# Second FFN's result gather: plain gathers into reused row buffers with Vector-engine adds for batches 3 to 7, and paced late scatters

A Trainium2 kernel in raw Bass, reviewed for correctness before it was run.

## The reference

~~~python
import numpy as np
import jax
import jax.numpy as jnp
def _softmax(x, axis=-1):
    return jax.nn.softmax(x, axis=axis)
def _gelu(x):
    return jax.nn.gelu(x, approximate=True)
def _silu(x):
    return jax.nn.silu(x)
def _sigmoid(x):
    return jax.nn.sigmoid(x)
def _layernorm(x, axis=-1, eps=1e-05):
    m = jnp.mean(x, axis=axis, keepdims=True)
    v = jnp.var(x, axis=axis, keepdims=True)
    return (x - m) / jnp.sqrt(v + eps)
def _scatter_add(tgt, idx, src, axis=0):
    return tgt.at[idx].add(src)
def _segment_sum(src, seg, n):
    return jax.ops.segment_sum(src, seg, n)
kernel_name = 'mk_hybrid_d1_jaxref_r8_9f4598'
def setup_inputs(seed: int=0):
    np.random.seed(seed)
    _w = jnp.asarray
    def _L0_attn_a_setup():
        import jax, jax.numpy as jnp
        import numpy as np
        import math
        N_EMBD = 128
        N_HEAD = 16
        HEAD_DIM = N_EMBD // N_HEAD
        BLOCK_SIZE = 256
        ROPE_BASE = 10000.0
        B, T = (4, 256)
        def _rope_cache(n_pos):
            theta = 1.0 / ROPE_BASE ** (jnp.arange(0, HEAD_DIM, 2, dtype=jnp.float32) / HEAD_DIM)
            idx_theta = jnp.arange(n_pos, dtype=jnp.float32)[:, None] * theta[None, :]
            return (jnp.cos(idx_theta), jnp.sin(idx_theta))
        def _apply_rope(x):
            cos, sin = _rope_cache(x.shape[1])
            cos = cos[None, :, None, :]
            sin = sin[None, :, None, :]
            xs = x.reshape(*x.shape[:-1], HEAD_DIM // 2, 2)
            x0, x1 = (xs[..., 0], xs[..., 1])
            out = jnp.stack([x0 * cos - x1 * sin, x1 * cos + x0 * sin], axis=-1)
            return out.reshape(x.shape)
        key = jax.random.key(seed)
        ks = jax.random.split(key, 5)
        x = jax.random.normal(ks[0], (B, T, N_EMBD), dtype=jnp.float32)
        s1 = 1.0 / math.sqrt(N_EMBD)
        W_attn = jax.random.uniform(ks[1], (N_EMBD, 3 * N_EMBD), jnp.float32, -s1, s1)
        b_attn = jax.random.uniform(ks[2], (3 * N_EMBD,), jnp.float32, -s1, s1)
        W_proj = jax.random.uniform(ks[3], (N_EMBD, N_EMBD), jnp.float32, -s1, s1)
        b_proj = jax.random.uniform(ks[4], (N_EMBD,), jnp.float32, -s1, s1)
        return {'x': x, 'W_attn': W_attn, 'b_attn': b_attn, 'W_proj': W_proj, 'b_proj': b_proj}
    _L0_attn_a_in = _L0_attn_a_setup()
    def _L0_attn_b_setup():
        import jax, jax.numpy as jnp
        import numpy as np
        ATT_WIDTH = 64
        def _band_mask(T, width, dtype):
            lower = width // 2
            upper = (width - 1) // 2
            i = jnp.arange(T)[:, None]
            j = jnp.arange(T)[None, :]
            keep = (i - j <= lower) & (j - i <= upper)
            return keep.astype(dtype)
        key = jax.random.key(seed)
        k1, k2, k3, k4 = jax.random.split(key, 4)
        B, T, H, D = (8, 256, 128, 128)
        scale = 1.0 / np.sqrt(H)
        return {'inputs': jax.random.normal(k1, (B, T, H), dtype=jnp.float32), 'WQ': jax.random.normal(k2, (H, D), dtype=jnp.float32) * scale, 'WK': jax.random.normal(k3, (H, D), dtype=jnp.float32) * scale, 'WV': jax.random.normal(k4, (H, D), dtype=jnp.float32) * scale}
    _L0_attn_b_in = _L0_attn_b_setup()
    def _L0_ffn_setup():
        import jax, jax.numpy as jnp
        import numpy as np
        N_HEADS = 4
        key = jax.random.key(seed)
        k1, k2, k3, k4 = jax.random.split(key, 4)
        dmodel, n_experts, expert_size = (128, 64, 128)
        B, S = (4, 256)
        x = jax.random.normal(k1, (B, S, dmodel), dtype=jnp.float32)
        expert_sel = jax.random.normal(k2, (n_experts, dmodel), dtype=jnp.float32) * dmodel ** (-0.5)
        keys = jax.random.normal(k3, (n_experts, dmodel, expert_size), dtype=jnp.float32) * dmodel ** (-0.5)
        values = jax.random.normal(k4, (n_experts, expert_size, dmodel), dtype=jnp.float32) * (n_experts * expert_size) ** (-0.5)
        return {'x': x, 'expert_sel': expert_sel, 'keys': keys, 'values': values}
    _L0_ffn_in = _L0_ffn_setup()
    _d = {'L0_attn_a_x': _L0_attn_a_in['x'], 'L0_attn_a_W_attn': _L0_attn_a_in['W_attn'], 'L0_attn_a_b_attn': _L0_attn_a_in['b_attn'], 'L0_attn_a_W_proj': _L0_attn_a_in['W_proj'], 'L0_attn_a_b_proj': _L0_attn_a_in['b_proj'], 'L0_attn_b_WQ': _L0_attn_b_in['WQ'], 'L0_attn_b_WK': _L0_attn_b_in['WK'], 'L0_attn_b_WV': _L0_attn_b_in['WV'], 'L0_ffn_expert_sel': _L0_ffn_in['expert_sel'], 'L0_ffn_keys': _L0_ffn_in['keys'], 'L0_ffn_values': _L0_ffn_in['values']}
    _x0 = _d['L0_attn_a_x']
    _d['L0_attn_a_x'] = jax.random.normal(jax.random.fold_in(jax.random.key(seed), 1), (8, 512, 128), dtype=_x0.dtype)
    del _x0
    return _d
def reference(L0_attn_a_x, L0_attn_a_W_attn, L0_attn_a_b_attn, L0_attn_a_W_proj, L0_attn_a_b_proj, L0_attn_b_WQ, L0_attn_b_WK, L0_attn_b_WV, L0_ffn_expert_sel, L0_ffn_keys, L0_ffn_values):
    def _L0_attn_a_ref(x, W_attn, b_attn, W_proj, b_proj):
        import jax, jax.numpy as jnp
        import numpy as np
        import math
        N_EMBD = 128
        N_HEAD = 16
        HEAD_DIM = N_EMBD // N_HEAD
        BLOCK_SIZE = 256
        ROPE_BASE = 10000.0
        B, T = (4, 256)
        def _rope_cache(n_pos):
            theta = 1.0 / ROPE_BASE ** (jnp.arange(0, HEAD_DIM, 2, dtype=jnp.float32) / HEAD_DIM)
            idx_theta = jnp.arange(n_pos, dtype=jnp.float32)[:, None] * theta[None, :]
            return (jnp.cos(idx_theta), jnp.sin(idx_theta))
        def _apply_rope(x):
            cos, sin = _rope_cache(x.shape[1])
            cos = cos[None, :, None, :]
            sin = sin[None, :, None, :]
            xs = x.reshape(*x.shape[:-1], HEAD_DIM // 2, 2)
            x0, x1 = (xs[..., 0], xs[..., 1])
            out = jnp.stack([x0 * cos - x1 * sin, x1 * cos + x0 * sin], axis=-1)
            return out.reshape(x.shape)
        Bx, Tx, C = x.shape
        qkv = jnp.einsum('btc,cd->btd', x, W_attn) + b_attn
        q, k, v = jnp.split(qkv, 3, axis=2)
        q = q.reshape(Bx, Tx, N_HEAD, HEAD_DIM).transpose(0, 2, 1, 3)
        k = k.reshape(Bx, Tx, N_HEAD, HEAD_DIM).transpose(0, 2, 1, 3)
        v = v.reshape(Bx, Tx, N_HEAD, HEAD_DIM).transpose(0, 2, 1, 3)
        q = _apply_rope(q)
        k = _apply_rope(k)
        scale = 1.0 / math.sqrt(HEAD_DIM)
        att = jnp.einsum('bhqd,bhkd->bhqk', q, k) * scale
        causal = jnp.tril(jnp.ones((Tx, Tx), dtype=bool))
        att = jnp.where(causal[None, None], att, -jnp.inf)
        att = jax.nn.softmax(att, axis=-1)
        y = jnp.einsum('bhqk,bhkd->bhqd', att, v)
        y = y.transpose(0, 2, 1, 3).reshape(Bx, Tx, C)
        return jnp.einsum('btc,cd->btd', y, W_proj) + b_proj
    def _L0_attn_b_ref(inputs, WQ, WK, WV):
        import jax, jax.numpy as jnp
        import numpy as np
        ATT_WIDTH = 64
        def _band_mask(T, width, dtype):
            lower = width // 2
            upper = (width - 1) // 2
            i = jnp.arange(T)[:, None]
            j = jnp.arange(T)[None, :]
            keep = (i - j <= lower) & (j - i <= upper)
            return keep.astype(dtype)
        B, T, H = inputs.shape
        D = WQ.shape[1]
        scale = jnp.asarray(D, inputs.dtype) ** 0.5
        q = jnp.einsum('bth,hd->btd', inputs, WQ)
        k = jnp.einsum('bth,hd->btd', inputs, WK)
        v = jnp.einsum('bth,hd->btd', inputs, WV)
        score = jnp.einsum('bqd,bkd->bqk', q, k) / scale
        local = _band_mask(T, ATT_WIDTH, score.dtype)
        score = score * local[None, :, :]
        attn = jax.nn.softmax(score, axis=-1)
        return jnp.einsum('bqk,bkd->bqd', attn, v)
    def _L0_ffn_ref(x, expert_sel, keys, values):
        import jax, jax.numpy as jnp
        import numpy as np
        N_HEADS = 4
        B, S, d = x.shape
        n_experts = keys.shape[0]
        xf = x.reshape(-1, d)
        N = xf.shape[0]
        logits = xf @ expert_sel.T
        sel = jax.nn.sigmoid(logits)
        sel_val, sel_idx = jax.lax.top_k(sel, N_HEADS)
        gates = jnp.zeros((N, n_experts), dtype=x.dtype)
        gates = gates.at[jnp.arange(N)[:, None], sel_idx].set(sel_val)
        h = jnp.einsum('nd,kde->nke', xf, keys)
        scores = jax.nn.relu(h) * gates[:, :, None]
        out = jnp.einsum('nke,kev->nv', scores, values)
        return out.reshape(B, S, -1)
    x = L0_attn_a_x
    x = x + _L0_attn_a_ref(_layernorm(x, axis=-1), L0_attn_a_W_attn, L0_attn_a_b_attn, L0_attn_a_W_proj, L0_attn_a_b_proj)
    x = x + _L0_ffn_ref(_layernorm(x, axis=-1), L0_ffn_expert_sel, L0_ffn_keys, L0_ffn_values)
    x = x + _L0_attn_b_ref(_layernorm(x, axis=-1), L0_attn_b_WQ, L0_attn_b_WK, L0_attn_b_WV)
    x = x + _L0_ffn_ref(_layernorm(x, axis=-1), L0_ffn_expert_sel, L0_ffn_keys, L0_ffn_values)
    return x
_drawn_inputs = setup_inputs
def setup_inputs(seed=0):
    import zlib
    import numpy as np
    out = dict(_drawn_inputs(seed))
    spreads = {}
    factors = {}
    for name, (base, spread) in spreads.items():
        noise = np.random.default_rng([zlib.crc32(name.encode()), seed]).standard_normal(out[name].shape)
        drawn = base * np.exp(spread * noise) if base else spread * noise
        out[name] = jnp.asarray(drawn.astype(out[name].dtype))
    for name, factor in factors.items():
        out[name] = (out[name] * factor).astype(out[name].dtype)
    return out
~~~

## The kernel before

This version passed the check below.

Parts that the change does not touch are left out, as marked.

~~~python
from contextlib import ExitStack
from collections import deque
from itertools import count, zip_longest
import concourse.bass as bass
from concourse import mybir
F32 = mybir.dt.float32
BF16 = mybir.dt.bfloat16
I32 = mybir.dt.int32
U32 = mybir.dt.uint32
ALU = mybir.AluOpType
ACT = mybir.ActivationFunctionType
AX = mybir.AxisListType
ENG = mybir.EngineType
P = 128
B, T, C = 8, 512, 128
TT = T // P
NT = B * TT
NH, HD = 16, 8
NP = NH // 2
NE, TOPK = 64, 4
ROWS = B * T * TOPK
HALF = B // 2
PAGES = 128
assert PAGES * P >= ROWS // 2 + NE * (P - 1)
G = 4
U = 6
GROUPS = PAGES // G
STEPS = GROUPS + 2
AHEAD = 5
FILLS = 16
LANES = 4
FLIGHT = 3
MAGIC = 12582912.0
ROOT_BITS = float(0x5F3759DF)
ROOT_STEPS = 3
EPS = 1e-5
SCALE_A = float(HD) ** -0.5
SCALE_B = float(C) ** -0.5
NEG = -1e30
JOBS = [
    (0, 1, "XT", 2), (0, 4, "Q", 2),
    (1, 0, "MROW1", 0), (1, 2, "K", 2), (1, 4, "RK", -2),
    (2, 1, "Y0", -1), (2, 3, "Y1", -1),
    (3, 0, "Y2", -1), (3, 2, "Y3", -1), (3, 4, "YT", -1),
    (4, 1, "PJ", -1), (4, 4, "TB", -2), (5, 0, "MROW0", 1),
    (5, 1, "V", 1),
    (6, 4, "NT", -1), (7, 1, "LG", -1),
]
SLOT_US = 0.8
FIRST_IT, LAST_IT = -3, B + 2
def there_is(name, b):
    return 0 <= b < B and (name != "TB" or b % HALF == HALF - 1)
def job_numbers():
    n, out = 0, {}
    for it in range(FIRST_IT, LAST_IT + 1):
        for _, _, name, off in JOBS:
            if there_is(name, it + off):
                out[name, it + off] = n
                n += 1
    return out
BJOBS = [(1, "S01", 0), (3, "S23", 0), (5, "NT", -1), (6, "LG", -1), (7, "P01", 0), (1, "P23", 0), (3, "XT", 1), (5, "O", 0),
         (6, "Q", 1), (7, "K", 1), (1, "RK", -1), (3, "V", 1), (5, "VO", 1), (6, "TB", -1)]
LAST_IT_B = B + 1
WIN = 192
OUTSIDE = T - WIN
PLACES = 14
BESIDE = {(0, 1): {-1: (10,) + 8 * (1,) + 5 * (0,), 0: PLACES * (1,), 1: 2 * (1,) + 12 * (0,)},
          (1, 0): {6: (0, 0, 0, 0, 0, 0, 1, 1, 1, 1, 1, 1, 1, 0), 7: (1, 0, 1, 1, 0, 1, 1, 1, 1, 0, 1, 0, 1, 0),
                   8: (1, 1, 1, 1, 1, 1, 0, 1, 0, 1, 1, 1, 0, 1)}}
def steps_beside(it, place):
    out = []
    for part, table in BESIDE.items():
        before = sum(n for i in table for p, n in enumerate(table[i]) if (i, p) < (it, place))
        if it in table:
            out += [part + (s,) for s in range(before, min(STEPS, before + table[it][place]))]
    return out
def e_depth(layer, half):
    return 1 if (layer, half) in BESIDE else 2
def bank_numbers():
    n, out = [0] * 8, {}
    for it in range(-1, LAST_IT_B + 1):
        for bank, name, off in BJOBS:
            if there_is(name, it + off):
                out[name, it + off] = bank, n[bank]
                n[bank] += 1
    return out
QK_UNITS = [(1, ((3, 0),)), (0, ((3, 0),)), (1, ((2, 0), (0, 384))), (0, ((2, 0), (0, 384)))]
MASKED = [(384, 512), (384, 512), (256, 512), (256, 512)]
KQ_UNITS = [(0, ((0, 0),)), (1, ((0, 0),)), (0, ((1, 0), (3, 384))), (1, ((1, 0), (3, 384)))]
PROB_AT = (0, 1024, 512, 1536, 2048)
def group_number(layer, half, s):
    return GROUPS * (2 * layer + half) + s
def uses(n, u):
    return (n - u + U - 1) // U
def transfer_order():
    out = [("scatter", 0, b) for b in range(B)] + [("gather", 0, 0), ("gather", 0, 1)]
    for b in range(-1, LAST_IT_B + 1):
        far, late = b + 3, b - 2
        if b <= 1:
            out.append(("gather", 0, far))
        if 0 <= late < B:
            out.append(("scatter", 1, late))
        if 1 < b < B - 3:
            out.append(("gather", 0, far))
    return out + [("gather", 1, b) for b in range(B)]
def landed_count(kind, layer, b):
    return 16 * TT * TOPK // LANES * (transfer_order().index((kind, layer, b)) + 1)
def early_steps(it, k):
    j = 8 * (it - B) + k - 3
    return [s for s in (2 * j, 2 * j + 1) if 0 <= s < STEPS]
def e_bank(first, layer, half, n):
    return first + (n % 2 if e_depth(layer, half) == 2 else 0)
# ... lines 113 to 116 left out
def build(nc, x_d, w_d, bcol_d, wproj_d, bproj_d, trig_row_d, trig_col_d, wqkv_b_d, esel_d, keys_d, values_d, out_d):
    job = job_numbers()
    bjob = bank_numbers()
    with ExitStack() as ctx:
        def sb(name, shape, dt=F32):
            return ctx.enter_context(nc.sbuf_tensor(name, shape, dt))
        def sem(name):
            return ctx.enter_context(nc.semaphore(name))
        qd = nc.dram_tensor("q_parts", [2, NH, 64, T], BF16).ap()
        kd = nc.dram_tensor("k_parts", [2, NH, 64, T], BF16).ap()
        md = nc.dram_tensor("max_rows", [4, 32, T], BF16).ap()
        sorted_d = [nc.dram_tensor(f"sorted_rows{h}", [PAGES * P, C], F32).ap() for h in range(2)]
        result_d = [[nc.dram_tensor(f"result_rows{l}_{h}", [PAGES * P, C], F32).ap() for h in range(2)] for l in range(2)]
# ... lines 130 to 225 left out
        destf = sb("dest_f", [P, TT * TOPK])
        dest = sb("dest", [P, NT * TOPK], I32)
        tile_e = sb("tile_experts", [1, 2 * PAGES], I32)
        ytf = yts[:, :, :, :].rearrange("p b g n -> p (b g) n")
        xs_a = sb("x_scaled", [P, TT * TOPK, C])
        xs_b = vaug[:, :, :, :, :].rearrange("p b t h (a d) -> p b (t h a d)", a=1).rearrange("p b (n c) -> p b n c", c=C)
        probw = ytf[:, 0:4, :].rearrange("p (b a) (r n) -> p b (a r) n", b=2, r=2)
        va, vb = (ytf[:, 4, :], ytf[:, 5, :]), (ytf[0:65, 6, :], ytf[0:65, 7, :])
# ... lines 234 to 244 left out
        ps = ctx.enter_context(nc.psum_tensor("ps", [P, 8, 512], F32))
# ... lines 246 to 287 left out
        dest_seq = sem("dest_seq")
        landed = [sem(f"landed{i}") for i in range(LANES)]
        zeros_made = sem("zeros_made")
        filled = [sem(f"rows_filled{h}") for h in range(2)]
        done_out = sem("done_out")
        bank_ready = [sem(f"bank_ready{i}") for i in range(8)]
        bank_free = [sem(f"bank_free{i}") for i in range(8)]
        own_seq = sem("own_seq")
        band_made = sem("band_made")
        ew_in = sem("expert_weights_in")
        x_in = [sem(f"x_in{i}") for i in range(U)]
        t1_ready, t1_done = sem("t1_ready"), sem("t1_done")
        h_ready, h_done = sem("h_ready"), sem("h_done")
        ktile_done = sem("ktile_done")
        y_ready, y_done = sem("y_ready"), sem("y_done")
        y_sent = [sem(f"y_sent{i}") for i in range(U)]
        scaled = sem("scaled")
        ln2 = sem("ln2")
        ln3 = sem("ln3")
        rstd2 = sem("rstd2")
        rstd3 = sem("rstd3")
        root_seq = sem("root_seq")
        strip_seq = sem("strip_seq")
        sum_seq = sem("sum_seq")
        nrow_done = sem("nrow_done")
        expb_done = sem("expb_done")
        rinv_done = sem("rinv_done")
        NCONST = 10
        NCONSTV = 7
        NPOS = 16
        BANDS = 6
        def scatter_chunk(it, k):
            return (it - 2, k - 5) if k >= 5 else (it - 3, k + 3)
        def scaled_rows(layer, b):
            return xs_b[:, b % 2] if layer else xs_a
        def evacuated(name, b):
            bank, n = bjob[name, b]
            return bank_free[bank], n + 1
        def apart(layer, expert_step):
            table = BESIDE.get((layer, 1 - layer), {})
            for s in range(sum(sum(places) for places in table.values()), STEPS):
                expert_step(layer, 1 - layer, s)
        def table_made(layer, half):
            b = HALF * half + HALF - 1
            return evacuated("TB", b) if layer else (misc_free, job["TB", b] + 1)
        def column_of(engine, half, page):
            at = PAGES * half + page
            return nc.values_load_multi_w_load_instructions(tile_e[0:1, at:at + G], (engine,), min_val=0, max_val=C * (NE - 1),
                                  skip_runtime_bounds_check_because="the page table holds columns of experts")[1]
        block = ctx.enter_context(nc.Block())
        @block.sync
        def _(sp):
# ... lines 340 to 354 left out
            def write_parts(b):
# ... lines 356 to 359 left out
                def write(part, q_rows, k_rows):
                    for d, n, rows in ((qd, 0, q_rows), (kd, 1, k_rows)):
                        for gi in rows:
                            sp.dma_start(d[par, :, 8 * gi:8 * gi + 8, :], part[:, n, :]).then_inc(parts_out, 16)
                sp.wait_ge(act_split, 4 * b + 2)
# ... lines 365 to 378 left out
            def max_rows(g):
                name = ("MROW1" if g % 2 else "MROW0", g // 2)
                s = g % 4
                sp.wait_ge(misc_free, job[name] + 1)
# ... lines 383 to 416 left out
            def expert_rows(layer, half):
                for lane in landed:
                    sp.wait_ge(lane, landed_count("scatter", layer, HALF * half + HALF - 1))
                if (layer, half) == (0, 0):
                    sp.wait_ge(pv_done, 4 * B)
                for s in range(GROUPS + AHEAD):
                    if s < GROUPS:
                        n = group_number(layer, half, s)
                        if n >= U:
                            sp.wait_ge(t1_ready, n - U + 1)
                        sp.dma_start(xin[:, G * (n % U):G * (n % U) + G, :],
                                     sorted_d[half].rearrange("(n g p) c -> n p g c", g=G, p=P)[s]).then_inc(x_in[n % U], 16)
                    if s >= AHEAD:
                        n = group_number(layer, half, s - AHEAD)
                        sp.wait_ge(y_done, n + 1)
                        sp.dma_start(result_d[layer][half].rearrange("(n g p) c -> n p g c", g=G, p=P)[s - AHEAD],
                                     yout[:, G * (n % U):G * (n % U) + G, :]).then_inc(y_sent[n % U], 16)
            for layer in range(2):
                for half in range(2):
                    expert_rows(layer, half)
            for b in range(B):
                for lane in landed:
                    sp.wait_ge(lane, landed_count("gather", 1, b))
                sp.dma_start(out_d.rearrange("(t p) c -> p t c", p=P)[:, TT * b:TT * b + TT, :],
                             x[:, TT * b:TT * b + TT, :]).then_inc(done_out, 16)
            sp.wait_ge(done_out, 16 * B)
        @block.tensor
        def _(pe):
            def begin(name, b):
                n = job[name, b]
                if n:
                    pe.wait_ge(misc_free, n)
            def scores_kq(pr, u):
                g, p = pr // 4, pr % 4
                s = g % 4
                if p == 0 and u == 0:
                    pe.wait_ge(mrow_landed[s], 32 * (g // 4 + 1))
                v = 5 * pr + u
                if v >= 2:
                    pe.wait_ge(exp_done, v - 1)
                def block(hb, pair, j, at):
                    rows, n = slice(64 * hb, 64 * hb + 64), T - P * j
                    return pe.matmul(ps[:, v % 2, at:at + n], kk[rows, s, pair, P * j:P * j + P], qs[rows, s, pair, P * j:T],
                                     start=True, stop=True)
                if u == 4:
                    yield block(p % 2, p - p % 2, 2, 0)
                    yield block(p % 2, p - p % 2 + 1, 2, 256).then_inc(s2_ready, 1)
                else:
                    hb, blocks = KQ_UNITS[u]
                    for n, (j, at) in enumerate(blocks):
# ... lines 467 to 470 left out
            def scores_qk(pr, u):
# ... lines 472 to 479 left out
                def block(hb, pair, i, lo, hi, at, first):
                    rows = slice(64 * hb, 64 * hb + 64)
                    return pe.matmul(bank[:, at:at + hi - lo], qs[rows, s, pair, P * i:P * i + P], kk[rows, s, pair, lo:hi],
                                     start=first, stop=False)
                if u == 4:
# ... lines 485 to 488 left out
                    lo, hi = P, 3 * P
                else:
                    hb, blocks = QK_UNITS[u]
                    for order, (i, at) in enumerate(blocks):
                        yield block(hb, p, i, 0, P * (i + 1), at, order == 0)
                    lo, hi = MASKED[u]
                rows, a = slice(64 * hb, 64 * hb + 64), (hi - lo) // P
                if n == 0:
                    pe.wait_ge(swapped, 7)
                masked = bank[:, lo:hi].rearrange("p (a n) -> p a n", a=a)
                low, high = ((identb, maskneg), (swapb, maskswap)) if hb == 0 else ((swapb, maskswap), (identb, maskneg))
                yield pe.matmul(masked, low[0][rows, :], low[1][rows, 0:a, :], start=False, stop=False)
                yield pe.matmul(masked[:, :, 64:P], high[0][rows, :], high[1][rows, 0:a, 64:P],
                                start=False, stop=True).then_inc(s1_ready, 1)
            def scores(kq, qk):
                for _ in zip_longest(qk, kq):
                    pass
            def values(grp, j):
                b = grp // 4
                if j == 0:
                    pe.wait_ge(sel_done, 2 * grp + 2)
                    pe.wait_ge(misc_free, job["V", b] + 1)
                    if grp:
                        pe.wait_ge(pv_evac, grp)
                    else:
                        pe.wait_ge(rotated, 14)
                for q in range(4):
                    hb = q % 2
                    r, at = (hb, 2048 + 256 * (q // 2)) if j == 2 else (q // 2, 1024 * hb + {0: 0, 1: 512, 3: 896}[j])
                    mm = pe.matmul(ps[32 * q:32 * q + 32, 6, P * j:T],
                                   vaug[:, b % 2, j, 4 * (grp % 4) + q, :],
# ... lines 520 to 541 left out
            def run(name, b):
# ... lines 543 to 548 left out
                elif name in ("XT", "NT", "YT"):
                    src = {"XT": xn0, "NT": xn1, "YT": ytok}[name]
                    if name != "YT":
                        pe.wait_ge(xn0_done if name == "XT" else xn1_done, TT * b + TT)
                    if name == "NT":
                        src = xn1[:, b % 2]
# ... lines 555 to 638 left out
            def attention_b(name, b):
# ... lines 640 to 689 left out
                elif name[0] == "P":
                    pe.wait_ge(expb_done, 2 * b + (1 if name == "P01" else 2))
                    for t in (int(name[1]), int(name[2])):
                        for j in range(2):
# ... lines 694 to 743 left out
        def _(act):
# ... lines 745 to 753 left out
            def scale(layer, b, some):
                xn, rows = xn1[:, b % 2], scaled_rows(layer, b)
                for n in some:
# ... lines 757 to 760 left out
                    else:
                        act.wait_ge(landed[n % LANES], landed_count("scatter", layer, b - 1 - layer) - 16 * (TT - 1 - t))
                    nc.scalar.activation(rows[:, n, :], xn[:, t, :], ACT.Copy,
                                         scale=top[:, TT * b + t, c:c + 1]).then_inc(scaled, 1)
# ... lines 765 to 949 left out
        def _(dve):
            def take(name, b):
                dve.wait_ge(misc_ready, job[name, b] + 1)
            def ln_stats(src, st, mv, rs, b, seq, each=13, applied=None):
                for t in range(TT):
                    nc.vector.bn_stats(st[:, t, :], src[:, t, :]).then_inc(seq, 1)
# ... lines 956 to 963 left out
                dve.wait_ge(seq, each * b + 8)
                nc.vector.tensor_scalar(rs[:, :], mv[:, :, 1], EPS, None, ALU.add).then_inc(seq, 1)
                yield 0.3
            def ln_apply(src, mv, rs, dst, b, seq, rstd):
# ... lines 968 to 974 left out
            def inverse_root(rs, b, seq, rstd):
# ... lines 976 to 979 left out
                for i in range(ROOT_STEPS):
# ... lines 981 to 987 left out
                    nc.vector.scalar_tensor_tensor(out=(rs if last else guess)[:, :], in0=slope[:, :], scalar=1.5, in1=guess[:, :],
                                                   op0=ALU.add, op1=ALU.mult).then_inc(rstd if last else root_seq, 1)
            def maxima(pr, u):
                p = pr % 4
# ... lines 992 to 1005 left out
            def max_parts(g):
# ... lines 1007 to 1010 left out
                if g:
                    dve.wait_ge(misc_ready, job["MROW0" if g % 2 else "MROW1", (g - 1) // 2] + 1)
                nc.vector.tensor_scalar(mcut[:, 0, :, 0], mblock[:, :, 3], -1.0, None, ALU.mult).then_inc(mrow_seq, 1)
                yield 0.6
                dve.wait_ge(mrow_seq, q + 1)
                nc.vector.tensor_scalar(mcut[:, 1:, :, 0], mx[:, 1:, :], -1.0, None, ALU.mult).then_inc(mrow_seq, 1)
                yield 0.4
                for i in range(2):
# ... lines 1019 to 1049 left out
            def choose(b, exp_done_sem, exp_done_n):
# ... lines 1051 to 1066 left out
                dve.wait_ge(top_seq, q + 9)
                nc.vector.tensor_copy(idxf[:, :, :], idx8[:, :, 0:TOPK]).then_inc(top_seq, 1)
                yield 0.7
                nc.vector.reciprocal(best[:, :, :], best[:, :, :]).then_inc(top_seq, 1)
                dve.wait_ge(top_seq, q + 11)
                nc.vector.tensor_scalar(top[:, TT * (b % B):TT * (b % B) + TT, :], best[:, :, :], -1.0, None, ALU.mult).then_inc(top_seq, 1)
                yield 0.8
                if b:
# ... lines 1075 to 1080 left out
            def positions(b, bank, ready, ready_n, free, free_n):
# ... lines 1082 to 1104 left out
                dve.wait_ge(pos_seq, v + 5)
                nc.vector.tensor_scalar(near_pages[:, :], part_pages[:, :], MAGIC, None, ALU.add).then_inc(pos_seq, 1)
                yield 0.3
                dve.wait_ge(pos_seq, v + 6)
                nc.vector.tensor_scalar(pages[:, q, :], near_pages[:, :], -MAGIC, None, ALU.add).then_inc(pos_seq, 1)
                yield 0.3
                dve.wait_ge(pos_seq, v + 7)
# ... lines 1112 to 1116 left out
                dve.wait_ge(pos_seq, v + 9)
                nc.vector.tensor_scalar(ends[:, h, :], upto[:, :], taken, None, ALU.add).then_inc(pos_seq, 1)
                yield 0.3
                dve.wait_ge(pos_seq, v + 10)
# ... lines 1121 to 1136 left out
            def owners(b):
                layer, half = b // B, b % B // HALF
                q = 5 * (2 * layer + half)
                dve.wait_ge(pos_seq, NPOS * (b + 1))
                nc.vector.tensor_scalar(owned[:, :, :], ends[:, :, :], page_no[:, 0:1], None, ALU.is_le).then_inc(own_seq, 1)
                yield 0.4
                dve.wait_ge(own_seq, q + 1)
# ... lines 1144 to 1154 left out
            def page_columns(b, bank, free):
                at = PAGES * (b % B // HALF)
                nc.vector.tensor_scalar(tile_e[0:1, at:at + PAGES], bank[0:1, 0:PAGES], float(C), None, ALU.mult).then_inc(free, 1)
            def position_products(b):
                dve.wait_ge(pos_seq, NPOS * (b + 1))
                if b:
                    dve.wait_ge(dest_seq, 2 * b)
                nc.vector.tensor_tensor(prods[1], oh[:, :, :, :],
                                        rpos[:, :, :].unsqueeze(2).broadcast_to([P, TT, TOPK, NE]), ALU.mult).then_inc(prod_done, 1)
            def destinations(b):
                dve.wait_ge(prod_done, b + 1)
# ... lines 1166 to 1170 left out
                dve.wait_ge(dest_seq, 2 * b + 1)
                nc.vector.tensor_copy(dest[:, 16 * (b % B):16 * (b % B) + 16], destf[:, :]).then_inc(dest_seq, 1)
                yield 0.7
            def expert_step(layer, half, s):
                if (layer, half, s) == (0, 0, 0):
                    dve.wait_ge(pv_done, 4 * B)
                if s < GROUPS:
                    n = group_number(layer, half, s)
                    dve.wait_ge(t1_ready, n + 1)
                    if n >= 2:
                        dve.wait_ge(h_ready, n - 1)
                    nc.vector.tensor_copy(xtt[:, n % 2, :], ps[:, e_bank(0, layer, half, n), :]).then_inc(t1_done, 1)
                if 1 <= s <= GROUPS:
                    n = group_number(layer, half, s - 1)
                    dve.wait_ge(h_ready, n + 1)
                    if n >= 2:
                        dve.wait_ge(y_ready, n - 1)
                    nc.vector.tensor_scalar(hidt[:, n % 2, :], ps[:, e_bank(2, layer, half, n), :], 0.0, None, ALU.max).then_inc(h_done, 1)
            nc.vector.memset(czero, 0.0).then_inc(consts_v, 1)
            nc.vector.memset(cone, 1.0).then_inc(consts_v, 1)
            nc.vector.memset(mhalf[:, :], -0.5).then_inc(consts_v, 1)
            nc.vector.memset(none_yet[:, :], 0.0).then_inc(consts_v, 1)
            nc.vector.memset(mcut[:, :, :, 3], 0.0).then_inc(consts_v, 1)
            nc.vector.memset(vaug[:, :, :, :, HD + 1:32], 0.0).then_inc(consts_v, 1)
            nc.vector.memset(vaug[:, :, :, :, HD:HD + 1], 1.0).then_inc(consts_v, 1)
            dve.wait_ge(consts, NCONST)
            dve.wait_ge(in_x, 16)
            waiting = deque()
            def finish(*works):
                for work in works:
                    for _ in work:
                        pass
            def advance(work, n):
                for _ in range(n):
                    next(work)
            def between_maxima(us):
                while waiting and us > 0:
                    took = next(waiting[0], None)
                    if took is None:
                        waiting.popleft()
                    else:
                        us -= took
            def route(b):
                yield from choose(b, misc_free, job["LG", b] + 1)
            parts_work = route_work = place_work = owner_work = stats1_work = stats0_work = send_work = ()
            for it, k in slots():
                pr = 8 * it + k + NP
                post, last, nxt = it - 1, it - 2, it + 3
                for u in range(5):
# ... lines 1220 to 1229 left out
                    if at == (1, 4) and 0 <= last < B:
                        place_work = positions(last, misc, misc_ready, job["RK", last] + 1, misc_free, job["RK", last] + 1)
                        next(place_work)
                        waiting.append(place_work)
                        if there_is("TB", last):
# ... lines 1235 to 1271 left out
                    if at == (7, 2) and 0 <= post < B:
                        route_work = route(post)
                        waiting.append(route_work)
                    between_maxima(SLOT_US if 0 <= pr < B * NP else 99.0)
                for s in early_steps(it, k):
                    expert_step(0, 0, s)
            def bank_take(name, b):
                bank, n = bjob[name, b]
                dve.wait_ge(bank_ready[bank], n + 1)
                return ps[:, bank, :], bank_free[bank]
            def score_rows(b):
                for pair in ("S01", "S23"):
# ... lines 1284 to 1291 left out
                dve.wait_ge(*evacuated("S23", b))
                nc.vector.tensor_scalar(nrow[:, b % 2, :], rowmax[:, b % 2, :], -SCALE_B, None, ALU.mult).then_inc(nrow_done, 1)
            def score_out(b):
                dve.wait_ge(expb_done, 2 * b + 2)
# ... lines 1296 to 1315 left out
                dve.wait_ge(*evacuated("XT", b))
                nc.vector.tensor_reduce(strips[:, 0:8], xnt[:, b % 2, 0:T].rearrange("p (s n) -> p s n", s=8), AX.X,
                                        ALU.add).then_inc(strip_seq, 1)
                dve.wait_ge(strip_seq, q + 1)
                nc.vector.tensor_copy(strips[:, 8:16], strips[:, 0:8]).then_inc(strip_seq, 1)
                dve.wait_ge(strip_seq, q + 2)
                nc.vector.tensor_tensor(pairs[:, :], strips[:, 0:15], strips[:, 1:16], ALU.add).then_inc(strip_seq, 1)
                dve.wait_ge(strip_seq, q + 3)
                nc.vector.tensor_tensor(four[:, :], pairs[:, 4:11:2], pairs[:, 6:13:2], ALU.add).then_inc(strip_seq, 1)
                dve.wait_ge(strip_seq, q + 4)
                if b:
                    bank, n = bjob["VO", b - 1]
                    dve.wait_ge(bank_ready[bank], n + 1)
                nc.vector.tensor_tensor(outside[:, :], four[:, :], strips[:, 3:10:2], ALU.add).then_inc(strip_seq, 1)
            def combined_stats(b):
                for lane in landed:
                    dve.wait_ge(lane, landed_count("gather", 0, b))
                finish(ln_stats(x[:, TT * b:TT * b + TT, :], st0, mv0, rs0, b, ln2))
                inverse_root(rs0, b, ln2, rstd2)
            def beside(it, place):
                for step in steps_beside(it, place):
                    expert_step(*step)
            apart(0, expert_step)
            dve.wait_ge(band_made, BANDS)
            for b in range(-1, LAST_IT_B + 1):
                r, nxt = b - 1, b + 1
                attend, route, prepare = 0 <= b < B, 0 <= r < B, nxt < B
                if attend:
                    score_rows(b)
                beside(b, 0)
                if route:
                    dve.wait_ge(scaled, 16 * (B + r - 1))
# ... lines 1348 to 1384 left out
                if route:
                    finish(place_rows)
                    if there_is("TB", r):
                        finish(owners(B + r))
                beside(b, 12)
                if route:
                    position_products(B + r)
                    finish(destinations(B + r))
                    if there_is("TB", r):
                        o, free = bank_take("TB", r)
                        page_columns(B + r, o, free)
                beside(b, 13)
            apart(1, expert_step)
            for s in range(STEPS):
                expert_step(1, 1, s)
        @block.gpsimd
        def _(pool):
            g = nc.gpsimd
            g.memset(ident[:, :], 0.0).then_inc(consts, 1)
            g.memset(maskneg[:, :, :], 0.0).then_inc(consts, 1)
            g.memset(onesb[:, :], 1.0).then_inc(consts, 1)
            g.memset(zeros, 0.0).then_inc(zeros_made, 1)
            g.memset(ones_f[:, :], 1.0).then_inc(consts, 1)
            g.iota(iota_e[:, :], pattern=[[1, NE]], base=0, channel_multiplier=0,
                   allow_small_or_imprecise_dtypes=True).then_inc(consts, 1)
            g.iota(page_no[:, :], pattern=[[1, 1]], base=0, channel_multiplier=1,
                   allow_small_or_imprecise_dtypes=True).then_inc(consts, 1)
            pool.wait_ge(consts, 6)
            g.affine_select(out=ident[:, :], in_=ident[:, :], compare_op=ALU.not_equal, fill=1.0, base=0,
                            pattern=[[-1, P]], channel_multiplier=1).then_inc(consts, 1)
            g.affine_select(out=maskneg[:, :, :], in_=maskneg[:, :, :], compare_op=ALU.is_ge, fill=NEG, base=0,
# ... lines 1416 to 1420 left out
            g.memset(wbb[:, 0:5 * P], 0.0).then_inc(swapped, 1)
            pool.wait_ge(swapped, 1)
            g.affine_select(out=swapb, in_=swapb, compare_op=ALU.not_equal, fill=1.0, base=64,
                            pattern=[[-1, P]], channel_multiplier=1).then_inc(swapped, 1)
            g.affine_select(out=maskswap, in_=maskswap, compare_op=ALU.is_ge, fill=NEG, base=64,
                            pattern=[[0, 2], [-1, P]], channel_multiplier=1).then_inc(swapped, 1)
            g.affine_select(out=upper, in_=upper, compare_op=ALU.is_ge, fill=NEG, base=-64,
                            pattern=[[0, 2], [-1, P]], channel_multiplier=1).then_inc(swapped, 1)
            pool.wait_ge(swapped, 4)
            g.affine_select(out=swapb, in_=swapb, compare_op=ALU.not_equal, fill=1.0, base=-64,
                            pattern=[[-1, P]], channel_multiplier=1).then_inc(swapped, 1)
            g.affine_select(out=upper, in_=upper, compare_op=ALU.is_ge, fill=0.0, base=-64,
                            pattern=[[0, 2], [0, P]], channel_multiplier=1).then_inc(swapped, 1)
            pool.wait_ge(swapped, 6)
            g.tensor_tensor(maskswap, maskswap, upper, ALU.add).then_inc(swapped, 1)
            transfers = count()
            def next_lane():
                n = next(transfers)
                if n >= FLIGHT:
                    pool.wait_ge(landed[(n - FLIGHT) % LANES], 16 * ((n - FLIGHT) // LANES + 1))
                return landed[n % LANES]
            def scatter(layer, b, n):
                lane = next_lane()
                pool.wait_ge(scaled, 16 * (B * layer + b) + n + 1)
                g.indirect_dma_start(sorted_d[b // HALF][:, :], bass.IndirectOffsetOnAxis(dest[:, 16 * b + n:16 * b + n + 1], 0),
                                     scaled_rows(layer, b)[:, n, :], None).then_inc(lane, 16)
            def gather(layer, b):
                if b % HALF == 0:
                    for u in range(U):
                        pool.wait_ge(y_sent[u], 16 * uses(group_number(layer, b // HALF, GROUPS), u))
                for c in range(TOPK):
                    for t in range(TT):
                        lane = next_lane()
                        at = 16 * b + TOPK * t + c
                        g.indirect_dma_start(x[:, TT * b + t, :], None, result_d[layer][b // HALF][:, :],
                                             bass.IndirectOffsetOnAxis(dest[:, at:at + 1], 0), compute_op=ALU.add).then_inc(lane, 16)
            def norm(b, mv, rs, rstd, dst, done):
                pool.wait_ge(rstd, b + 1)
                for t in range(TT):
                    g.tensor_scalar(dst[:, t, :], x[:, TT * b + t, :], mv[:, t, 0:1], rs[:, t:t + 1],
                                    ALU.subtract, ALU.mult).then_inc(done, 1)
            pool.wait_ge(consts_v, NCONSTV)
            for it, k in slots():
                if k == 5 and 0 <= it - 1 < B:
                    b = it - 1
                    pool.wait_ge(ln1, 9 * b + 9)
                    g.tensor_tensor(rs1[:, :], rs1[:, :], mhalf[:, :], ALU.pow).then_inc(rstd1, 1)
                    if b >= 2:
                        pool.wait_ge(scaled, 16 * (b - 1))
                    norm(b, mv1, rs1, rstd1, xn1[:, b % 2], xn1_done)
                if k == 6 and 0 <= it + 3 < B:
# ... lines 1472 to 1489 left out
                if 0 <= b < B:
                    if k == 0:
                        pool.wait_ge(xn0_done, TT * b + TT)
                        if b == 0:
                            pool.wait_ge(rotated, 14)
                        xb = x[:, TT * b:TT * b + TT, :]
                        g.tensor_tensor(xb, xb, bproj[:, :].unsqueeze(1).broadcast_to([P, TT, C]), ALU.add).then_inc(xb_done, 1)
                    if k == 2:
                        for n in range(2):
# ... lines 1499 to 1505 left out
                if 0 <= b < B:
                    if k == 3:
# ... lines 1508 to 1510 left out
                        g.tensor_tensor(prods[0], oh[:, :, :, :],
                                        rpos[:, :, :].unsqueeze(2).broadcast_to([P, TT, TOPK, NE]), ALU.mult).then_inc(prod_done, 1)
                b, c = scatter_chunk(it, k)
                if 0 <= b < B:
                    if c == 0:
                        if b % HALF == 0:
                            pool.wait_ge(filled[b // HALF], 16 * FILLS // 2)
                        pool.wait_ge(dest_seq, 2 * b + 2)
                    for n in (2 * c, 2 * c + 1):
# ... lines 1520 to 1530 left out
            pool.wait_ge(band_made, 4)
            g.memset(band[:, 0, 0:32], 0.0).then_inc(band_made, 1)
            g.memset(band[:, 2, 160:WIN], 0.0).then_inc(band_made, 1)
            gather(0, 0)
            gather(0, 1)
            for b in range(-1, LAST_IT_B + 1):
                far, late = b + 3, b - 2
                if b <= 1:
                    gather(0, far)
                if 0 <= late < B:
                    pool.wait_ge(dest_seq, 2 * (B + late) + 2)
                    pool.wait_ge(ln3, 13 * late + 13)
                    pool.wait_ge(t1_ready, GROUPS * (late // HALF + 1))
                    for n in range(TT * TOPK):
                        scatter(1, late, n)
                if 1 < b < B - 3:
                    gather(0, far)
            for b in range(B):
                gather(1, b)
def kernel(**inputs):
    import numpy as np
    import concourse.bacc as bacc
    from concourse.bass_utils import run_bass_kernel_spmd
    a = {k: np.ascontiguousarray(v) for k, v in inputs.items()}
    swap = np.arange(C) ^ 1
    wa, ba = a["L0_attn_a_W_attn"], a["L0_attn_a_b_attn"]
    theta = (1.0 / np.float32(10000.0) ** (np.arange(0, HD, 2, dtype=np.float32) / np.float32(HD))).astype(np.float32)
    angle = (np.arange(C) // HD).astype(np.float32) * theta[(np.arange(C) % HD) // 2]
    sign = np.where(np.arange(C) % 2 == 0, -1.0, 1.0).astype(np.float32)
    trig = np.stack([np.cos(angle), np.sin(angle) * sign]).astype(np.float32)
    arrays = {
# ... lines 1562 to 1575 left out
    args = [nc.dram_tensor(k, v.shape, F32, kind="ExternalInput").ap() for k, v in arrays.items()]
    out = nc.dram_tensor("out", (B * T, C), F32, kind="ExternalOutput").ap()
    build(nc, *args, out)
    r = run_bass_kernel_spmd(nc, [arrays], core_ids=[0])
    return r.results[0]["out"].reshape(B, T, C)
~~~

## The change

For the last five batches of the second FFN, the expert results are no longer accumulated into `x` by the gathering DMAs. They are gathered plainly into three row buffers that are idle by then (`xs_a` and the two halves of `xs_b`), and the Vector engine adds the four chosen-expert parts to `x` one after another. A new semaphore `added` orders the adds, the reuse of the buffers and the output store. The scatters of batches 5 to 7 are also spaced out by small Pool memsets of the first attention's weight tile, counted by `rested`.

~~~diff
--- before.py
+++ after.py
@@ -29,8 +29,10 @@
 AHEAD = 5
 FILLS = 16
 LANES = 4
 FLIGHT = 3
+PLAIN = tuple((1, b) for b in range(3, B))
+PACED_FROM = 5
 MAGIC = 12582912.0
 ROOT_BITS = float(0x5F3759DF)
 ROOT_STEPS = 3
 EPS = 1e-5
@@ -301,8 +303,10 @@
         ktile_done = sem("ktile_done")
         y_ready, y_done = sem("y_ready"), sem("y_done")
         y_sent = [sem(f"y_sent{i}") for i in range(U)]
         scaled = sem("scaled")
+        rested = sem("rested")
+        added = sem("added")
         ln2 = sem("ln2")
         ln3 = sem("ln3")
         rstd2 = sem("rstd2")
         rstd3 = sem("rstd3")
@@ -319,8 +323,17 @@
         def scatter_chunk(it, k):
             return (it - 2, k - 5) if k >= 5 else (it - 3, k + 3)
         def scaled_rows(layer, b):
             return xs_b[:, b % 2] if layer else xs_a
+        gather_buffers = (xs_a, xs_b[:, 0], xs_b[:, 1])
+        def gather_buffer(layer, b):
+            return b % 3 if layer else 0
+        def gathered_rows(layer, b):
+            return gather_buffers[gather_buffer(layer, b)]
+        def last_reader(layer, b):
+            mine = PLAIN.index((layer, b))
+            earlier = [n for n in range(mine) if gather_buffer(*PLAIN[n]) == gather_buffer(layer, b)]
+            return TOPK * (earlier[-1] + 1) if earlier else 0
         def evacuated(name, b):
             bank, n = bjob[name, b]
             return bank_free[bank], n + 1
         def apart(layer, expert_step):
@@ -434,10 +447,13 @@
             for layer in range(2):
                 for half in range(2):
                     expert_rows(layer, half)
             for b in range(B):
-                for lane in landed:
-                    sp.wait_ge(lane, landed_count("gather", 1, b))
+                if (1, b) not in PLAIN:
+                    for lane in landed:
+                        sp.wait_ge(lane, landed_count("gather", 1, b))
+                else:
+                    sp.wait_ge(added, TOPK * (PLAIN.index((1, b)) + 1))
                 sp.dma_start(out_d.rearrange("(t p) c -> p t c", p=P)[:, TT * b:TT * b + TT, :],
                              x[:, TT * b:TT * b + TT, :]).then_inc(done_out, 16)
             sp.wait_ge(done_out, 16 * B)
         @block.tensor
@@ -1185,8 +1201,16 @@
                     dve.wait_ge(h_ready, n + 1)
                     if n >= 2:
                         dve.wait_ge(y_ready, n - 1)
                     nc.vector.tensor_scalar(hidt[:, n % 2, :], ps[:, e_bank(2, layer, half, n), :], 0.0, None, ALU.max).then_inc(h_done, 1)
+            def add_rows(layer, b):
+                xb = x[:, TT * b:TT * b + TT, :]
+                for c in range(TOPK):
+                    for lane in landed:
+                        dve.wait_ge(lane, landed_count("gather", layer, b) - 16 * (TOPK - 1 - c))
+                    if c:
+                        dve.wait_ge(added, TOPK * PLAIN.index((layer, b)) + c)
+                    nc.vector.tensor_tensor(xb, xb, gathered_rows(layer, b)[:, TT * c:TT * c + TT, :], ALU.add).then_inc(added, 1)
             nc.vector.memset(czero, 0.0).then_inc(consts_v, 1)
             nc.vector.memset(cone, 1.0).then_inc(consts_v, 1)
             nc.vector.memset(mhalf[:, :], -0.5).then_inc(consts_v, 1)
             nc.vector.memset(none_yet[:, :], 0.0).then_inc(consts_v, 1)
@@ -1327,10 +1351,14 @@
                     bank, n = bjob["VO", b - 1]
                     dve.wait_ge(bank_ready[bank], n + 1)
                 nc.vector.tensor_tensor(outside[:, :], four[:, :], strips[:, 3:10:2], ALU.add).then_inc(strip_seq, 1)
             def combined_stats(b):
-                for lane in landed:
-                    dve.wait_ge(lane, landed_count("gather", 0, b))
+                if (0, b) in PLAIN:
+                    add_rows(0, b)
+                    dve.wait_ge(added, TOPK * (PLAIN.index((0, b)) + 1))
+                else:
+                    for lane in landed:
+                        dve.wait_ge(lane, landed_count("gather", 0, b))
                 finish(ln_stats(x[:, TT * b:TT * b + TT, :], st0, mv0, rs0, b, ln2))
                 inverse_root(rs0, b, ln2, rstd2)
             def beside(it, place):
                 for step in steps_beside(it, place):
@@ -1396,8 +1424,11 @@
                 beside(b, 13)
             apart(1, expert_step)
             for s in range(STEPS):
                 expert_step(1, 1, s)
+            for b in range(B):
+                if (1, b) in PLAIN:
+                    add_rows(1, b)
         @block.gpsimd
         def _(pool):
             g = nc.gpsimd
             g.memset(ident[:, :], 0.0).then_inc(consts, 1)
@@ -1432,9 +1463,14 @@
             g.affine_select(out=upper, in_=upper, compare_op=ALU.is_ge, fill=0.0, base=-64,
                             pattern=[[0, 2], [0, P]], channel_multiplier=1).then_inc(swapped, 1)
             pool.wait_ge(swapped, 6)
             g.tensor_tensor(maskswap, maskswap, upper, ALU.add).then_inc(swapped, 1)
-            transfers = count()
+            transfers, rests = count(), count(1)
+            def rest():
+                n = next(rests)
+                if n > 1:
+                    pool.wait_ge(rested, n - 1)
+                g.memset(w[:, :], 0.0).then_inc(rested, 1)
             def next_lane():
                 n = next(transfers)
                 if n >= FLIGHT:
                     pool.wait_ge(landed[(n - FLIGHT) % LANES], 16 * ((n - FLIGHT) // LANES + 1))
@@ -1447,14 +1483,20 @@
             def gather(layer, b):
                 if b % HALF == 0:
                     for u in range(U):
                         pool.wait_ge(y_sent[u], 16 * uses(group_number(layer, b // HALF, GROUPS), u))
+                adding = (layer, b) not in PLAIN
+                if not adding and last_reader(layer, b):
+                    pool.wait_ge(added, last_reader(layer, b))
                 for c in range(TOPK):
                     for t in range(TT):
                         lane = next_lane()
                         at = 16 * b + TOPK * t + c
-                        g.indirect_dma_start(x[:, TT * b + t, :], None, result_d[layer][b // HALF][:, :],
-                                             bass.IndirectOffsetOnAxis(dest[:, at:at + 1], 0), compute_op=ALU.add).then_inc(lane, 16)
+                        rows, index = result_d[layer][b // HALF][:, :], bass.IndirectOffsetOnAxis(dest[:, at:at + 1], 0)
+                        if adding:
+                            g.indirect_dma_start(x[:, TT * b + t, :], None, rows, index, compute_op=ALU.add).then_inc(lane, 16)
+                        else:
+                            g.indirect_dma_start(gathered_rows(layer, b)[:, TT * c + t, :], None, rows, index).then_inc(lane, 16)
             def norm(b, mv, rs, rstd, dst, done):
                 pool.wait_ge(rstd, b + 1)
                 for t in range(TT):
                     g.tensor_scalar(dst[:, t, :], x[:, TT * b + t, :], mv[:, t, 0:1], rs[:, t:t + 1],
@@ -1542,8 +1584,10 @@
                     pool.wait_ge(ln3, 13 * late + 13)
                     pool.wait_ge(t1_ready, GROUPS * (late // HALF + 1))
                     for n in range(TT * TOPK):
                         scatter(1, late, n)
+                        if late >= PACED_FROM:
+                            rest()
                 if 1 < b < B - 3:
                     gather(0, far)
             for b in range(B):
                 gather(1, b)
~~~

## The check

The check is the build for the chip, then a run in the instruction-level simulator with its race detector on. The run must end, and the outputs must be finite and agree with the reference within bounds. The ways it can end:

A. it passes
B. a data race: two accesses to the same memory (SBUF, PSUM or DRAM) that nothing orders, a PSUM bank conflict among them
C. a semaphore race: a wait that different increments can meet, or an increment or clear that is not ordered with a wait and can change what the wait sees
D. deadlock or hang: instructions wait on each other for ever, whether the build finds the cycle, the simulator stops, or the run times out
E. NaN or inf turns up in an output or on the way
F. wrong values: finite, but they differ from the reference by more than the check allows
G. a read of memory that was never written or still holds another tile's data, or an access out of bounds
H. the build refuses the kernel: no space, an operand or instruction that the hardware rules do not allow, or a check of the builder such as low-precision accumulation
I. the chip stops the program with an error

## The review, before the run

**Landing counts.** `transfer_order()` is unchanged and each gather still issues 16 DMAs, so every `landed_count` keeps its meaning. Each batch starts at a multiple of 16 with `c` outer and `t` inner, so DMA `4c+t` uses lane `t`. Each lane therefore gains 16 per `c`. `landed_count(...) - 16 * (TOPK - 1 - c)` is base+16, +32, +48, +64 for c = 0..3, which is exact. With `FLIGHT = 3` and four lanes, DMA n-4 has landed before DMA n is issued. One lane thus never has two DMAs in flight, and a threshold cannot be met by a mixture of increments.

**`added`.** `PLAIN` is (1,3)..(1,7), indices 0 to 4. The Vector engine runs them in that order with four increments each, 20 in all.
- SP waits for 4, 8, 12, 16, 20 before storing b = 3..7.
- Within a batch, the in-place add c waits for `4*index + c`, so the read of `xb` follows the previous write.
- c = 0 needs no wait on the previous batch, because the rows of `x` differ.

**Buffer reuse among gathers.** `b % 3` maps 3→`xs_a`, 4→`xs_b[:, 0]`, 5→`xs_b[:, 1]`, 6→`xs_a`, 7→`xs_b[:, 0]`. `last_reader` gives 4 for (1,6) and 8 for (1,7). These are the completion counts of (1,3) and (1,4). The other three get 0, which is right for a first use.

**Earlier users of the buffers.** `xs_a` was the source of the first FFN's scatters. Pool has waited on those lanes many times over. `xs_b` was the source of scatters (1,0)..(1,7). The 64 gather DMAs of (1,0)..(1,3) carry lane waits past them before (1,4) writes. Pool also waited on `scaled` before each scatter, which orders ACT's writes. Experts cannot share `xs_a`: `early_steps` already runs them while layer-0 scatters still read it.

**Source rows.** (1,0) waits for all of half 0's `y_sent` and (1,4) for half 1's. The index `16*b + TOPK*t + c` is unchanged. Destination slot `TT*c + t` matches the slice `TT*c:TT*c+TT` added to `x[:, TT*b:TT*b+TT]`, and both are [P, 4, 128].

**`x`.** Rows of batches 3 to 7 no longer receive layer-1 DMA writes. The attention-B update and norm reads precede routing, scaling and the expert work that `add_rows` follows. The output store is behind `added`.

**Deadlock.** `add_rows` comes after every `expert_step(1, 1, s)`, so half 1's results never wait on it. Gather (1,6) waits for the adds of (1,3), which need only gather (1,3), already issued. The wait graph has no cycle.

**Pacing.** `rest()` runs 48 times. Call n waits for `rested >= n-1`, so the Pool writes to `w` are ordered among themselves. The first comes after `t1_ready >= 64`. PE raises that count for the last group of layer 0 half 1, behind every attention-A matmul that could read `w`.

**Place of least trust.** The declaration of `w` and some of the phase-B views are in omitted lines. If `band` or another attention-B tile shared `w`, the memset at `late = 5` (Pool's iteration 7) would race with batch 7. `w_d` is a separate argument from `wqkv_b_d` and `esel_d`. The names suggest that the second attention's weights sit in `wbb`'s storage, so `w` looks dead. This is closed only by inference.

**Other.** No allocation is added, only two semaphores. No PSUM access changes. Both add operands start at partition 0. The sum order over c is the same as before. If `vaug` were bf16, gathered rows would be rounded, but the layer-1 scatter already uses the same view. `combined_stats` keeps its old path, since `PLAIN` has no (0, b).

A 0.83, B 0.08, C 0.01, D 0.02, E 0.01, F 0.02, G 0.01, H 0.02, I 0.00

Forecast: A

## The result

The version passed the check. It also gave the right result on a Trainium2 chip.

## Which parts matter

Each of these was run through the same check:

- the change without its part at lines 1455 to 1546 (from `g.indirect_dma_start(x[:, TT * b + t, :], None, result_d[layer][b // H`) of the kernel before: failed with a data race ("RaceCondition: Single-core race (core 0) / READ(x_res) without proper synchronization with prior op WRITE(x_res) that updates landed0 to 1792, but this READ only waited on landed0 >= 1744. The prior op is SDMA packets on SWDGE queue 0 (qPoolDynamic) engines 0,1,2,3,4,5,6,7,8,9,10,11,12,13,14,15 (#444 on engine 0). / Prior Instruction I-26325 :  PL DMACopy out=[dt.float32@x_res_set+1536:[[4096, 128], [1, 128]]] in=[dt.float32@result_rows1_0_set:[[128, 16384], [1, 128]], dt.int32@dest_set+51:[[128, 128], [1, 1]], R[Pool_last_index_26323]] queue=qPoolDynami")

## Why

**Landing before the add.** `transfer_order()` puts `("gather", 1, 3)` at index 27, so `landed_count` gives 64 * 28 = 1792 per lane. `add_rows` waits for that count minus `16 * (TOPK - 1 - c)`: 1744, 1760, 1776, 1792. The gather loop has `c` outside `t`, and a batch is 16 transfers over four lanes, so each `c` adds 16 to every lane.

A threshold cannot be met by a mixture of two transfers. `next_lane` with `FLIGHT = 3` makes transfer n-1 wait for n-4, so the lane is idle when n is issued. Putting `t` outside `c` would have made 1744 mean one token tile's four choices, and the first add would have read slots not yet filled (not run).

**The destination.** The reduced run decides this place. With the part from line 1455 taken out, the gather accumulates into `x` again while the Vector engine still adds. The report gives a READ of `x_res` that waited for `landed0 >= 1744`, which is the wait for b = 3, c = 0. The write raises `landed0` to 1792.

The write's operands identify it. Offset 1536 is row 12, so b = 3, t = 0. `dest_set+51` is 16 * 3 + 3, so c = 3. That is transfer 27 * 16 + 12 = 444, the number in the report. The staged wait is therefore enough only because the DMAs for these batches write `gathered_rows(layer, b)` and leave `x` alone.

By the hunk positions, the range 1455 to 1546 may also take in the `rest()` calls. The race reported concerns only the gather.

**Reuse of the three buffers.** `b % 3` sends 3 and 6 to `xs_a`, and 4 and 7 to `xs_b[:, 0]`. `last_reader` returns 4 and 8, the totals of `added` after batches 3 and 4, and Pool waits with `pool.wait_ge(added, last_reader(layer, b))`. Without that wait, gather (1,6) could overwrite rows that the adds of batch 3 still read (not run).

**The scatters that read these buffers earlier.** Layer 0's are transfers 0 to 127, and (1,3) starts at 432. The last from `xs_b` ends at transfer 383, and (1,4) starts at 448. The lane waits cover both.

**The chain of adds.** The adds update `xb` in place, and each one after a batch's first waits for `TOPK * PLAIN.index((layer, b)) + c` before reading it. The VectorE page says program order alone does not make a read after a write safe on that engine. The store waits for 4 to 20 on `added`, one step of four per batch.

**No cycle.** `add_rows` follows every `expert_step(1, 1, s)`. Gather (1,6) needs the adds of batch 3. Besides the expert steps before them on the Vector engine, those wait on no gather later than (1,3), which Pool issues earlier.

**The cleared weight tile.** The memset of `w` starts with scatters of `late = 5`, after `t1_ready >= 64`, the last group of layer 0. The declaration and readers of `w` are in omitted lines. The passing check reported no race on `w` and no output outside its bounds, but does not show which line ensures that.

**Not settled.** No run isolates the waits on `added`, `last_reader` or the pacing. Whether the pacing matters, to speed or to anything else, is not shown.

## On a chip

The race detector covers the orderings it models, and a simulator pass alone would leave open whether the DMA completion counts hold on silicon. The DMA page says only the full 16 shows that a transfer's data landed, which the waits respect, and the reported Trainium2 run also gave the right result. How much the result depends on timing or on the pacing is not shown.

## The review in hindsight

The forecast was right. The step that decided it was the count "Each lane therefore gains 16 per `c`", together with the argument that no lane ever has two transfers in flight. The reduced run fails on exactly that threshold, 1744 for c = 0 of batch 3, once the destination is `x` again. This agrees with the arithmetic and shows why it matters that rows of batches 3 to 7 "no longer receive layer-1 DMA writes".

The mapping of the three buffers and the values 4 and 8 from `last_reader` agree with the code. The doubt about `w` was stated as an inference from names and given a modest chance, which fits what was visible.

One argument was left looser than the rest: "Pool has waited on those lanes many times over" gives no numbers. Layer 0's scatters end at transfer 127 and gather (1,3) starts at transfer 432, which closes the point at once.

## What to carry to other kernels

When an accumulating DMA is replaced by a plain transfer plus an engine add, check that the DMA's destination moved as well: a staged wait that suits a private buffer is a race if the DMA still writes the tensor being summed. Work the partial count out per lane from the loop order, and check that no lane has two transfers in flight, since the DMA page shows that mixed completions can meet a threshold early. Then follow each reused buffer from its last reader's count to its next writer's wait.
